# A change to a kernel

A Trainium2 kernel in raw Bass. Each change is traced through the code before it is run; then its result is given, and at the end why.

## The inputs

From the reference program:

~~~python
kernel_name = 'mk_vit_tower_cls_d1_tok_img768_r4_37ea9d'
~~~

The reference program's inputs, by name, type and shape:

~~~text
x: float32 [8, 3, 128, 128]
cls_tok: float32 [1, 1, 192]
L0_tok_patch_w: float32 [192, 3, 16, 16]
L0_tok_patch_b: float32 [192]
L0_tok_ln_g: float32 [192]
L0_tok_ln_b: float32 [192]
L0_tok_qkv_w: float32 [192, 576]
L0_tok_qkv_b: float32 [576]
L0_tok_proj_w: float32 [192, 192]
L0_tok_proj_b: float32 [192]
L0_tok_ff1_w: float32 [192, 768]
L0_tok_ff1_b: float32 [768]
L0_tok_ff2_w: float32 [768, 192]
L0_tok_ff2_b: float32 [192]
L0_attn_qkv_w: float32 [576, 192]
L0_attn_proj_w: float32 [192, 192]
L0_attn_proj_b: float32 [192]
L0_attn_rand_matrix: float32 [12, 16, 32]
L0_ffn_norm1_w: float32 [192]
L0_ffn_norm1_b: float32 [192]
L0_ffn_qkv_w: float32 [576, 192]
L0_ffn_qkv_b: float32 [576]
L0_ffn_proj_w: float32 [192, 192]
L0_ffn_proj_b: float32 [192]
L0_ffn_norm2_w: float32 [192]
L0_ffn_norm2_b: float32 [192]
L0_ffn_w_gate: float32 [192, 8]
L0_ffn_W1: float32 [8, 192, 768]
L0_ffn_b1: float32 [8, 768]
L0_ffn_W2: float32 [8, 768, 192]
L0_ffn_b2: float32 [8, 192]
~~~

## The kernel

This version passes the check below. Parts that the changes do not touch are left out, as marked.

~~~python
from contextlib import ExitStack
import numpy as np
import concourse.bass as bass
from concourse import mybir
F32 = mybir.dt.float32
F32R = mybir.dt.float32r
ALU = mybir.AluOpType
ACT = mybir.ActivationFunctionType
AXX = mybir.AxisListType.X
IMAGES = 8
PATCHES = 64
TOKENS = PATCHES + 1
D = 192
CH = 96
KC = D // CH
HEADS = 12
HD = D // HEADS
PAD = 32
HPC = 128 // PAD
HC = HEADS // HPC
HIDDEN = 768
FC = HIDDEN // 128
EXPERTS = 8
GROUPS = 2
GI = IMAGES // GROUPS
ALL = IMAGES * TOKENS
NG = GI * TOKENS
GATE_ROWS = 104
GATE_TILES = ALL // GATE_ROWS
EPS = 1e-5
DENOM_EPS = 1e-12
FEATURES = 2 * HD
SCALE = float(HD) ** -0.5
# ... lines 34 to 38 left out
def build_tower(nc, dram, out):
    ctx = ExitStack()
    with ctx:
        def sem(name):
            return ctx.enter_context(nc.semaphore(name))
        cursor = [-(-nc.sbuf_base // 64) * 64]
        def reserve(nbytes):
            at = cursor[0]
            cursor[0] += -(-nbytes // 64) * 64
            return at
        def place(name, shape, at, dt=F32):
            return nc.alloc_sbuf_tensor_at(name, shape, dt, offset=at)
        def own(name, shape, dt=F32):
            return place(name, shape, reserve(4 * int(np.prod(shape[1:]))), dt)
# ... lines 53 to 64 left out
        def vec(name, c=None):
            i = 2 * COLS96.index(name)
            return cols96[:, i:i + KC] if c is None else cols96[:, i + c:i + c + 1]
        def col(name, j):
            i = 0
            for n, w in COLS128:
                if n == name:
                    return cols128[:, i + j:i + j + 1]
                i += w
# ... lines 74 to 77 left out
        at_xc = reserve(4 * KC * ALL)
# ... lines 79 to 91 left out
        def tok_place(name, shape):
            t = place(name, shape, tok_off[0])
            tok_off[0] += 4 * int(np.prod(shape[1:]))
            return t
# ... lines 96 to 120 left out
        hg = place("hg", [128, FC, ALL], at_u)
        hh = place("hh", [128, FC, ALL], at_u + 4 * FC * ALL, F32R)
        hl = place("hl", [128, FC, ALL], at_u + 4 * 2 * FC * ALL, F32R)
# ... lines 124 to 132 left out
        w1f = own("w1f", [CH, KC, HIDDEN])
        w2f = own("w2f", [128, FC, D])
        n1, n2 = 4 * KC * HIDDEN, 4 * FC * D
        at_s = [reserve(2 * n1 + 2 * n2), at_s1]
        w1h = [place(f"w1h{s}", [CH, KC, HIDDEN], at_s[s], F32R) for s in range(2)]
        w1l = [place(f"w1l{s}", [CH, KC, HIDDEN], at_s[s] + n1, F32R) for s in range(2)]
        w2h = [place(f"w2h{s}", [128, FC, D], at_s[s] + 2 * n1, F32R) for s in range(2)]
        w2l = [place(f"w2l{s}", [128, FC, D], at_s[s] + 2 * n1 + n2, F32R) for s in range(2)]
        gate_b = [own(f"gate_b{s}", [128, ALL]) for s in range(2)]
        gh = place("gh", [128, ALL], at_xc)
        gates_T = place("gates_T", [EXPERTS, ALL], at_sq)
        outbuf = z
        xh = own("xh", [CH, KC, ALL], F32R)
        xl = own("xl", [CH, KC, ALL], F32R)
        logit = own("logit", [GATE_ROWS, GATE_TILES, EXPERTS])
        cmp_gt = own("cmp_gt", [GATE_ROWS, GATE_TILES, EXPERTS, EXPERTS])
        cmp_eq = own("cmp_eq", [GATE_ROWS, GATE_TILES, EXPERTS, EXPERTS])
        rank = own("rank", [GATE_ROWS, GATE_TILES * EXPERTS])
        gsum = own("gsum", [GATE_ROWS, GATE_TILES])
        gates = own("gates", [GATE_ROWS, GATE_TILES, EXPERTS])
        ps = ctx.enter_context(nc.psum_tensor("ps", [128, 8, 512], F32))
        gates_dram = nc.dram_tensor("gates_by_expert", [EXPERTS, ALL], F32, kind="Internal").ap()
        PS = FC // 2
# ... lines 156 to 169 left out
        consts_set = sem("consts_set")
# ... lines 171 to 225 left out
        perf_rden = sem("perf_rden")
        perf_odone = sem("perf_odone")
        xh_ready = sem("xh_ready")
        xl_ready = sem("xl_ready")
        gl_ready = sem("gl_ready")
        gchain = sem("gchain")
        gexp = sem("gexp")
        gt_ready = sem("gt_ready")
        gt_taken = sem("gt_taken")
        g_stored = sem("g_stored")
        g_loaded = [sem(f"g_loaded{s}") for s in range(2)]
        w1_loaded = sem("w1_loaded")
        w2_loaded = sem("w2_loaded")
        w1_hi = sem("w1_hi")
        w1_lo = sem("w1_lo")
        w2_hi = sem("w2_hi")
        w2_lo = sem("w2_lo")
        e1_ready = sem("e1_ready")
        e1_gelu = sem("e1_gelu")
        gated = sem("gated")
        h_hi = sem("h_hi")
        h_lo = sem("h_lo")
        hidden_read = sem("hidden_read")
        y_ready = sem("y_ready")
        base_ready = sem("base_ready")
# ... lines 251 to 253 left out
        def cols(g, tokens):
            return slice(g * GI * tokens, (g + 1) * GI * tokens)
        MEAN, VAR, PT0, VB, OB = (4, 5), (6, 7), 3, 5, 6
        KLB, PVB, KVB, POB = 0, 1, 2, 3
        @block.sync
        def _(sp):
            for i in range(PS):
                k = slice(2 * i, 2 * i + 2)
                sp.dma_start(patch_w[:, k], dram["patch_w"][:, k]).then_inc(loaded[f"patch_w{i}"], 16)
                sp.dma_start(patches[:, k], dram["patches"][:, k]).then_inc(loaded[f"patches{i}"], 16)
            for name, dst in loads:
                sp.dma_start(dst[:], dram[name]).then_inc(loaded[name], 16)
                if name == "tok_wo":
                    sp.dma_start(w1f[:], dram["w1"][0]).then_inc(w1_loaded, 16)
                    sp.dma_start(w2f[:], dram["w2"][0]).then_inc(w2_loaded, 16)
            sp.wait_ge(gt_taken, 2)
            sp.dma_start(gates_dram, gates_T[:]).then_inc(g_stored, 16)
            sp.wait_ge(g_stored, 16)
            sp.dma_start(gate_b[0][:], gates_dram[0:1, :].partition_broadcast(128)).then_inc(g_loaded[0], 16)
            def next_expert(u, s, row):
                sp.wait_ge(w1_lo, u)
                sp.dma_start(w1f[:], row(dram["w1"])).then_inc(w1_loaded, 16)
                sp.wait_ge(w2_lo, u)
                sp.dma_start(w2f[:], row(dram["w2"])).then_inc(w2_loaded, 16)
            def next_gates(u, s):
                sp.dma_start(gate_b[s][:], gates_dram[bass.ds(u, 1), :].partition_broadcast(128)
                             ).then_inc(g_loaded[s], 16)
            sp.dma_start(gate_b[1][:], gates_dram[1:2, :].partition_broadcast(128)).then_inc(g_loaded[1], 16)
            next_expert(1, 1, lambda w: w[1])
            with sp.Fori(0, (EXPERTS - 2) // 2) as i:
                for s in range(2):
                    u = 2 * i + (2 + s)
                    next_expert(u, s, lambda w: w[bass.ds(u, 1)].rearrange("o p k n -> (o p) k n"))
                    sp.wait_ge(gated, FC * (u - 1))
                    next_gates(u, s)
            for g in range(GROUPS):
                sp.wait_ge(out_ready, g + 1)
                sp.dma_start(out[:, :, cols(g, TOKENS)], outbuf[:, :, cols(g, TOKENS)]).then_inc(stored, 16)
            sp.wait_ge(stored, 16 * GROUPS)
        @block.gpsimd
        def _(pool):
            def copies(T, q_src, x_src, q_read, x_read, before):
                def one(b):
                    n = before + b
                    if not (isinstance(n, int) and n == 0):
                        pool.wait_ge(q_read, n)
                    nc.gpsimd.tensor_copy(q_img[:, :, 0:T], q_src[:, :, bass.ds(b * T, T)]).then_inc(q_copied, 1)
                    if not (isinstance(n, int) and n == 0):
                        pool.wait_ge(x_read, n)
                    nc.gpsimd.tensor_copy(x_img[:, :, 0:T], x_src[:, :, bass.ds(b * T, T)]).then_inc(x_copied, 1)
                one(0)
                with pool.Fori(1, IMAGES) as b:
                    one(b)
            def lo1(s, u):
                pool.wait_ge(w1_hi, u + 1)
                nc.gpsimd.tensor_tensor(w1l[s][:], w1f[:], w1h[s][:].bitcast(F32), ALU.subtract).then_inc(w1_lo, 1)
            def lo2(s, u):
                pool.wait_ge(w2_hi, u + 1)
                nc.gpsimd.tensor_tensor(w2l[s][:], w2f[:], w2h[s][:].bitcast(F32), ALU.subtract).then_inc(w2_lo, 1)
            pool.wait_ge(q_taken, GROUPS * HC)
            copies(PATCHES, qT, ffo, s_ready, v_ready, 0)
            lo1(0, 0)
            pool.wait_ge(f_done, 2 * GROUPS * HC)
            copies(TOKENS, fk, nrm, kl_ready, perf_vready, 0)
            pool.wait_ge(q_taken, 2 * GROUPS * HC)
            copies(TOKENS, qT, nrm, s_ready, v_ready, IMAGES)
            for g in range(GROUPS):
                c = cols(g, TOKENS)
                pool.wait_ge(xh_ready, g + 1)
                nc.gpsimd.tensor_tensor(xl[:, :, c], nrm[:, :, c], xh[:, :, c].bitcast(F32),
                                        ALU.subtract).then_inc(xl_ready, 1)
            def iteration(u, s, last=False):
                if not last:
                    lo1(1 - s, u + 1)
                lo2(s, u)
            iteration(0, 0)
            with pool.Fori(0, (EXPERTS - 2) // 2) as i:
                iteration(2 * i + 1, 1)
                iteration(2 * i + 2, 0)
            iteration(EXPERTS - 1, 1, last=True)
        @block.scalar
        def _(act):
# ... lines 336 to 350 left out
            def affine(ready, before, w, b, dst, done):
                for g in range(GROUPS):
                    act.wait_ge(ready, before + g + 1)
                    for c in range(KC):
                        last = nc.scalar.activation(dst[:, c, cols(g, TOKENS)], z[:, c, cols(g, TOKENS)],
                                                    ACT.Identity, scale=vec(w, c), bias=vec(b, c))
                    last.then_inc(done, 1)
            def gelus(f):
                for g in range(GROUPS):
                    for m in range(FC):
                        t = (f * GROUPS + g) * FC + m
                        act.wait_ge(ff1_ready, t + 1)
                        nc.scalar.activation(hid[:, m, cols(g, PATCHES)], ps[:, t % 4, 0:GI * PATCHES],
                                             ACT.Gelu_apprx_tanh, bias=col("tok_ff1_b", m)).then_inc(ff1_gelu, 1)
            def take_q(a, T, bias):
                for g in range(GROUPS):
                    for c in range(HC):
                        t = (a * GROUPS + g) * HC + c
                        act.wait_ge(q_ready, t + 1)
                        nc.scalar.activation(qT[:, c, cols(g, T)], ps[:, t % 2, 0:GI * T], ACT.Identity,
                                             bias=col(bias, c)).then_inc(q_taken, 1)
            def attention(a, T):
                def exp(b):
                    n = IMAGES * a + b
                    act.wait_ge(sub_done, n + 1)
                    act.wait_ge(pt_ready, n)
                    nc.scalar.activation(eprob[0:T, :, 0:T], prob[0:T, :, 0:T], ACT.Exp,
                                         scale=SCALE).then_inc(exp_done, 1)
                def take_v(b):
                    n = IMAGES * a + b
                    act.wait_ge(v_ready, n + 1)
                    nc.scalar.copy(vpad[0:T, :, 0:HD],
                                   ps[0:T, VB, 0:D].rearrange("p (h d) -> p h d", d=HD)).then_inc(v_taken, 1)
                def take_pt(b):
                    n = IMAGES * a + b
                    act.wait_ge(pt_ready, n + 1)
                    half = HEADS // 2
                    for j in range(2):
                        last = nc.scalar.copy(
                            probT[0:T, half * j:half * (j + 1), 0:T],
                            ps[0:T, PT0 + j, 0:half * T].rearrange("p (h t) -> p h t", t=T))
                    last.then_inc(pt_taken, 1)
                def reciprocal(b):
                    n = IMAGES * a + b
                    act.wait_ge(den_ready, n + 1)
                    nc.scalar.activation(lden[:, :, 0:T], den[:, :, 0:T], ACT.Ln).then_inc(den_log, 1)
                    act.wait_ge(den_log, n + 1)
                    nc.scalar.activation(rden[:, :, 0:T], lden[:, :, 0:T], ACT.Exp,
                                         scale=-1.0).then_inc(rden_ready, 1)
# ... lines 400 to 408 left out
            def exp_and_log():
                nc.scalar.preload_act_table_set("natural_log_exp_and_others")
            exp_and_log()
            act.wait_ge(loaded["cols96"], 16)
            for g in range(GROUPS):
# ... lines 414 to 418 left out
                last.then_inc(tokx_ready, 1)
            act.wait_ge(consts_set, 2)
            layernorm(0, PATCHES)
            act.wait_ge(loaded["cols128"], 16)
# ... lines 423 to 428 left out
            act.wait_ge(w1_loaded, 16)
            nc.scalar.copy(w1h[0][:], w1f[:]).then_inc(w1_hi, 1)
            layernorm(1, TOKENS)
            for g in range(GROUPS):
# ... lines 433 to 445 left out
            def take_kv(b):
                act.wait_ge(kv_ready, b + 1)
                for j in range(HPC):
                    r = slice(PAD * j, PAD * (j + 1))
                    last = nc.scalar.activation(
                        kvbd[r, :, r], ps[r, KVB, 0:HC * 128].rearrange("p (c n) -> p c n", c=HC)[:, :, r],
                        ACT.Copy, scale=1.0 / FEATURES)
                last.then_inc(kv_taken, 1)
            def key_features(b):
                act.wait_ge(kl_ready, b + 1)
                nc.scalar.activation(kfeat[:], ps[0:TOKENS, KLB, 0:HC * 128], ACT.Exp).then_inc(kf_done, 1)
                act.wait_ge(perf_vready, b + 1)
                nc.scalar.copy(vpad[:, :, 0:HD],
                               ps[0:TOKENS, PVB, 0:D].rearrange("p (h d) -> p h d", d=HD)
                               ).then_inc(perf_vtaken, 1)
# ... lines 461 to 480 left out
            def hi1(s, u):
                act.wait_ge(w1_loaded, 16 * (u + 1))
                nc.scalar.copy(w1h[s][:], w1f[:]).then_inc(w1_hi, 1)
            def hi2(s, u):
                act.wait_ge(w2_loaded, 16 * (u + 1))
                nc.scalar.copy(w2h[s][:], w2f[:]).then_inc(w2_hi, 1)
            def rounded(u, m):
                t = FC * u + m
                act.wait_ge(gated, t + 1)
                nc.scalar.copy(hh[:, m, :], gh[:]).then_inc(h_hi, 1)
            def gelu(u, m):
                t = FC * u + m
                act.wait_ge(e1_ready, t + 1)
                p = 2 * (m % 2)
                first = sum(w for _, w in COLS128[:7])
                nc.scalar.activation(hg[:, m, :].rearrange("p (g t) -> p g t", g=GROUPS), ps[:, p:p + 2, 0:NG],
                                     ACT.Gelu, bias=cols128[:, bass.ds(first + t, 1)]).then_inc(e1_gelu, 1)
            def iteration(u, s, first=False, last=False):
                for m in range(FC):
                    if not first:
                        rounded(u - 1, m)
                    gelu(u, m)
                    if m == 1 and not last:
                        hi1(1 - s, u + 1)
                    if m == 3:
                        hi2(s, u)
            iteration(0, 0, first=True)
            with act.Fori(0, (EXPERTS - 2) // 2) as i:
                iteration(2 * i + 1, 1)
                iteration(2 * i + 2, 0)
            iteration(EXPERTS - 1, 1, last=True)
            for m in range(FC):
                if m == FC - 1:
                    act.wait_ge(hidden_read, 1)
                rounded(EXPERTS - 1, m)
        @block.vector
        def _(dve):
            def layernorm(n, T, src, wait_src, dst=None):
                for g in range(GROUPS):
                    c, v = cols(g, T), GROUPS * n + g + 1
                    wait_src(g)
                    dve.wait_ge(ln_mean, v)
                    mean = ps[0:CH, MEAN[g], 0:GI * T].unsqueeze(1).to_broadcast([CH, KC, GI * T])
                    nc.vector.tensor_tensor(xc[:, :, c], src[:, :, c], mean, ALU.subtract).then_inc(ln_xc, 1)
                for g in range(GROUPS):
# ... lines 526 to 528 left out
                    r = rstd[:, c].unsqueeze(1).to_broadcast([CH, KC, GI * T])
                    nc.vector.tensor_tensor((dst or z)[:, :, c], xc[:, :, c], r, ALU.mult).then_inc(ln_z, 1)
            def take_k(a, T, bias):
                for g in range(GROUPS):
                    for c in range(HC):
                        t = (a * GROUPS + g) * HC + c
                        dve.wait_ge(k_ready, t + 1)
                        nc.vector.scalar_tensor_tensor(
                            kbd[:, c, :, cols(g, T)],
                            ps[:, 2 + t % 2, 0:GI * T].unsqueeze(1).to_broadcast([128, HPC, GI * T]),
                            col(bias, c),
                            headmask[:].unsqueeze(2).to_broadcast([128, HPC, GI * T]),
                            ALU.add, ALU.mult).then_inc(k_taken, 1)
            shuffle = [HD + i % HD for i in range(PAD)]
            def attention(a, T):
                first = IMAGES * a
                def centre(n):
                    dve.wait_ge(s_ready, n + 1)
                    sc = ps[0:T, 0:HC, 0:HPC * T].rearrange("p c (h t) -> p c h t", t=T)
                    nc.vector.tensor_reduce(rowmax[0:T, :].rearrange("p (c h) -> p c h", c=HC), sc,
                                            AXX, ALU.max).then_inc(max_ready, 1)
                    dve.wait_ge(max_ready, n + 1)
                    dve.wait_ge(exp_done, n)
                    m = rowmax[0:T, :].rearrange("p (c h) -> p c h", c=HC).unsqueeze(3).to_broadcast(
                        [T, HC, HPC, T])
                    nc.vector.tensor_tensor(
                        prob[0:T, :, 0:T].rearrange("p (c h) t -> p c h t", c=HC), sc, m,
                        ALU.subtract).then_inc(sub_done, 1)
                def normalise(n1):
                    dve.wait_ge(consts_set, 3)
                    dve.wait_ge(o_ready, n1)
                    o = ps[:, OB, 0:HC * T].rearrange("p (c t) -> p c t", t=T)
                    nc.vector.stream_shuffle(den[:, :, 0:T], o, shuffle).then_inc(den_ready, 1)
                    dve.wait_ge(rden_ready, n1)
                    nc.vector.tensor_tensor(oT[:, :, bass.ds((n1 - first - 1) * T, T)], o, rden[:, :, 0:T],
                                            ALU.mult).then_inc(o_done, 1)
                centre(first)
                centre(first + 1)
                with dve.Fori(first + 1, first + IMAGES - 1) as n:
                    centre(n + 1)
                    normalise(n)
                normalise(first + IMAGES - 1)
                normalise(first + IMAGES)
            def take_proj(p, T, fn):
                for g in range(GROUPS):
                    for m in range(KC):
                        dve.wait_ge(proj_ready, 4 * p + 2 * g + m + 1)
                        fn(m, cols(g, T), ps[0:CH, 4 + 2 * g + m, 0:GI * T]).then_inc(proj_taken, 1)
            def proj_bias(i, name):
                dve.wait_ge(pbe_ready, i + 1)
                nc.vector.tensor_tensor(proj_b_eff[:, i, :], ps[0:CH, 7, 0:KC], vec(name),
                                        ALU.add).then_inc(pbe_done, 1)
                dve.wait_ge(pbe_done, i + 1)
            nc.vector.memset(vpad[:], 1.0).then_inc(consts_set, 1)
            nc.vector.memset(eps_col[:], EPS).then_inc(consts_set, 1)
            nc.vector.memset(kvbd[:], 0.0).then_inc(consts_set, 1)
            dve.wait_ge(loaded["pos"], 16)
            dve.wait_ge(loaded["cols96"], 16)
            for c in range(KC):
                last = nc.vector.tensor_scalar(pos_b[:, c, :], pos[:, c, :], vec("tok_ln_b", c), None, ALU.add)
            last.then_inc(posb_ready, 1)
            layernorm(0, PATCHES, tokx, lambda g: dve.wait_ge(tokx_ready, g + 1))
            dve.wait_ge(posb_ready, 1)
            for g in range(GROUPS):
                c = cols(g, PATCHES)
# ... lines 594 to 600 left out
            def take_ff2(f, fn):
                for g in range(GROUPS):
                    for m in range(KC):
                        dve.wait_ge(ff2_ready, 4 * f + 2 * g + m + 1)
                        fn(g, m, cols(g, PATCHES), ps[0:CH, 4 + 2 * g + m, 0:GI * PATCHES]).then_inc(ff2_taken, 1)
# ... lines 606 to 614 left out
            nc.vector.tensor_copy(h_img[:, :, :, 0],
                                  vec("cls").unsqueeze(2).to_broadcast([CH, KC, IMAGES])).then_inc(cls_set, 1)
            take_ff2(1, lambda g, m, c, p: nc.vector.scalar_tensor_tensor(
                h_img[:, m, GI * g:GI * (g + 1), 1:TOKENS], p.rearrange("p (b t) -> p b t", t=PATCHES),
                vec("tok_ff2_b", m), x1[:, m, c].rearrange("p (b t) -> p b t", t=PATCHES),
                ALU.add, ALU.add))
            dve.wait_ge(cls_set, 1)
            layernorm(1, TOKENS, h, lambda g: dve.wait_ge(ff2_taken, 4 + 2 * (g + 1)), nrm)
            for g in range(GROUPS):
                for c in range(2 * HC):
                    t = 2 * HC * g + c
                    dve.wait_ge(f_lin, t + 1)
                    dst = fq if c < HC else fk
                    nc.vector.tensor_tensor(dst[:, c % HC, cols(g, TOKENS)], flin[:, t % 2, :],
                                            ps[:, t % 4, 0:NG], ALU.mult).then_inc(f_done, 1)
            with dve.Fori(1, IMAGES + 1) as n:
                dve.wait_ge(consts_set, 3)
                dve.wait_ge(perf_oready, n)
                o = ps[:, POB, 0:HC * TOKENS].rearrange("p (c t) -> p c t", t=TOKENS)
                nc.vector.stream_shuffle(den[:], o, shuffle).then_inc(perf_den, 1)
                dve.wait_ge(perf_den, n)
                nc.vector.tensor_scalar(rden[:], den[:], DENOM_EPS, None, ALU.max).then_inc(clamp_done, 1)
                dve.wait_ge(clamp_done, n)
                nc.vector.reciprocal(lden[:], rden[:]).then_inc(perf_rden, 1)
                dve.wait_ge(perf_rden, n)
                nc.vector.tensor_tensor(oT[:, :, bass.ds((n - 1) * TOKENS, TOKENS)], o, lden[:],
                                        ALU.mult).then_inc(perf_odone, 1)
            take_proj(1, TOKENS, lambda m, c, p: nc.vector.scalar_tensor_tensor(
                h[:, m, c], p, vec("perf_proj_b", m), h[:, m, c], ALU.add, ALU.add))
            layernorm(2, TOKENS, h, lambda g: dve.wait_ge(proj_taken, 4 + 2 * (g + 1)), x2)
            for g in range(GROUPS):
                c = cols(g, TOKENS)
                nc.vector.tensor_tensor(rstd2[:, c], ps[0:CH, VAR[g], 0:NG], rstd[:, c], ALU.mult
                                        ).then_inc(twice_half, 1)
                dve.wait_ge(twice_half, g + 1)
                nc.vector.tensor_tensor(rstd2[:, c], rstd2[:, c], rstd[:, c], ALU.mult).then_inc(twice_var, 1)
            for g in range(GROUPS):
                c = cols(g, TOKENS)
                dve.wait_ge(twice_rstd, g + 1)
                dve.wait_ge(ln_z, 2 * GROUPS + g + 1)
                nc.vector.tensor_tensor(z[:, :, c], x2[:, :, c],
                                        rstd2[:, c].unsqueeze(1).to_broadcast([CH, KC, NG]),
                                        ALU.mult).then_inc(twice_z, 1)
            take_k(1, TOKENS, "ffn_k_b")
            proj_bias(1, "ffn_proj_b")
            attention(1, TOKENS)
            take_proj(2, TOKENS, lambda m, c, p: nc.vector.scalar_tensor_tensor(
                xp[:, m, c], p, proj_b_eff[:, 1, m:m + 1], x2[:, m, c], ALU.add, ALU.add))
            layernorm(3, TOKENS, xp, lambda g: dve.wait_ge(proj_taken, 8 + 2 * (g + 1)))
            nc.vector.tensor_tensor(h[:], h[:], xp[:], ALU.add).then_inc(base_ready, 1)
            steps = [0]
            def step(ins):
                steps[0] += 1
                ins.then_inc(gchain, 1)
                dve.wait_ge(gchain, steps[0])
            TT, EE = GATE_TILES, EXPERTS
# ... lines 671 to 686 left out
            dve.wait_ge(gexp, 1)
            step(nc.vector.tensor_tensor(gates[:], gates[:], rank[:].rearrange("p (t e) -> p t e", e=EE), ALU.mult))
            step(nc.vector.tensor_reduce(gsum[:], gates[:], AXX, ALU.add))
            step(nc.vector.reciprocal(gsum[:], gsum[:]))
            step(nc.vector.tensor_tensor(gates[:], gates[:],
                                         gsum[:].unsqueeze(2).to_broadcast([GATE_ROWS, TT, EE]), ALU.mult))
            dve.wait_ge(gt_ready, 1)
            n = 4 * GATE_ROWS
            nc.vector.tensor_copy(gates_T[:, 0:n], ps[0:EE, 5, 0:n]).then_inc(gt_taken, 1)
            nc.vector.tensor_copy(gates_T[:, n:ALL], ps[0:EE, 6, 0:GATE_ROWS]).then_inc(gt_taken, 1)
            def iteration(u, s, turn):
                dve.wait_ge(g_loaded[s], 16 * (turn + 1))
                for m in range(FC):
                    t = FC * u + m
                    dve.wait_ge(e1_gelu, t + 1)
                    if not (isinstance(t, int) and t == 0):
                        dve.wait_ge(h_lo, t)
                    nc.vector.tensor_tensor(gh[:], hg[:, m, :], gate_b[s][:], ALU.mult).then_inc(gated, 1)
                    dve.wait_ge(h_hi, t + 1)
                    nc.vector.tensor_tensor(hl[:, m, :], gh[:], hh[:, m, :].bitcast(F32),
                                            ALU.subtract).then_inc(h_lo, 1)
            iteration(0, 0, 0)
            with dve.Fori(0, (EXPERTS - 2) // 2) as i:
                iteration(2 * i + 1, 1, i)
                iteration(2 * i + 2, 0, i + 1)
            iteration(EXPERTS - 1, 1, (EXPERTS - 2) // 2)
            dve.wait_ge(base_ready, 1)
            for g in range(GROUPS):
                for m in range(KC):
                    dve.wait_ge(y_ready, 2 * g + m + 1)
                    last = nc.vector.tensor_tensor(outbuf[:, m, cols(g, TOKENS)], h[:, m, cols(g, TOKENS)],
                                                   ps[0:CH, 4 + 2 * g + m, 0:NG], ALU.add)
                last.then_inc(out_ready, 1)
        @block.tensor
        def _(pe):
            def product(dst, pairs):
                for i, (lhsT, rhs) in enumerate(pairs):
                    last = nc.tensor.matmul(dst, lhsT, rhs, start=i == 0, stop=i == len(pairs) - 1)
                return last
            def layernorm(n, T, src, wait_src):
                for g in range(GROUPS):
                    wait_src(g)
                    product(ps[0:CH, MEAN[g], 0:GI * T],
                            [(mean_w[:], src[:, k, cols(g, T)]) for k in range(KC)]).then_inc(ln_mean, 1)
                for g in range(GROUPS):
                    pe.wait_ge(ln_sq, GROUPS * n + g + 1)
                    product(ps[0:CH, VAR[g], 0:GI * T],
                            [(mean_w[:], sq[:, k, cols(g, T)]) for k in range(KC)]).then_inc(ln_var, 1)
# ... lines 735 to 750 left out
            def queries_keys(a, blk, T, src, wait_src):
                for g in range(GROUPS):
                    wait_src(g)
                    for c in range(HC):
                        t = (a * GROUPS + g) * HC + c
                        if t >= 2:
                            pe.wait_ge(q_taken, t - 1)
                            pe.wait_ge(k_taken, t - 1)
                        for w, bank, done in ((wq, t % 2, q_ready), (wk, 2 + t % 2, k_ready)):
                            product(ps[:, bank, 0:GI * T],
                                    [(w[blk][:, k, c * 128:(c + 1) * 128], src[:, k, cols(g, T)])
                                     for k in range(KC)]).then_inc(done, 1)
            def value_bias(blk, name):
                for m in range(KC):
                    last = product(ps[0:CH, 7, m:m + 1],
                                   [(wo[blk][:, c, m * CH:(m + 1) * CH], col(name, c)) for c in range(HC)])
                last.then_inc(pbe_ready, 1)
            def values(b, k, T, blk, bank, taken, before, done):
                pe.wait_ge(x_copied, IMAGES * k + b + 1)
                if not (isinstance(b, int) and before + b == 0):
                    pe.wait_ge(taken, before + b)
                product(ps[0:T, bank, 0:D],
                        [(x_img[:, c, 0:T], wv[blk][:, c, :]) for c in range(KC)]).then_inc(done, 1)
            def attention(a, k, T, blk):
                first = IMAGES * a
                def scores(n):
                    pe.wait_ge(q_copied, n + IMAGES * (k - a) + 1)
                    if not (isinstance(n, int) and n == 0):
                        pe.wait_ge(sub_done, n)
                    for c in range(HC):
                        last = nc.tensor.matmul(
                            ps[0:T, c, 0:HPC * T].rearrange("p (h t) -> p h t", t=T),
                            q_img[:, c, 0:T], kbd[:, c, :, bass.ds((n - first) * T, T)], start=True, stop=True)
                    last.then_inc(s_ready, 1)
                def vals(n):
                    pe.wait_ge(x_copied, n + IMAGES * (k - a) + 1)
                    if not (isinstance(n, int) and n == 0):
                        pe.wait_ge(v_taken, n)
                    product(ps[0:T, VB, 0:D],
                            [(x_img[:, c, 0:T], wv[blk][:, c, :]) for c in range(KC)]).then_inc(v_ready, 1)
                def transposes(n):
                    have("ident")
                    pe.wait_ge(exp_done, n + 1)
                    if not (isinstance(n, int) and n == 0):
                        pe.wait_ge(pt_taken, n)
                    for i in range(HEADS):
                        j, o = divmod(i, HEADS // 2)
                        last = nc.tensor.transpose(ps[0:T, PT0 + j, o * T:(o + 1) * T], eprob[0:T, i, 0:T],
                                                   ident[0:T, 0:T])
                    last.then_inc(pt_ready, 1)
                def output_free(n1):
                    if not (isinstance(n1, int) and n1 == 1):
                        pe.wait_ge(o_done, n1 - 1)
                def weigh(n1):
                    pe.wait_ge(consts_set, 1)
                    pe.wait_ge(pt_taken, n1)
                    pe.wait_ge(v_taken, n1)
                    for i in range(HEADS):
                        c, j = divmod(i, HPC)
                        last = nc.tensor.matmul(ps[PAD * j:PAD * (j + 1), OB, c * T:(c + 1) * T],
                                                vpad[0:T, i, :], probT[0:T, i, 0:T], start=True, stop=True)
                    last.then_inc(o_ready, 1)
                def step(n, last=False):
                    if not last:
                        scores(n + 1)
                    output_free(n)
                    vals(n)
                    weigh(n)
                    transposes(n)
# ... lines 820 to 830 left out
            def project(blk, T, wait_src):
                for g in range(GROUPS):
                    wait_src(g)
                    for m in range(KC):
                        product(ps[0:CH, 4 + 2 * g + m, 0:GI * T],
                                [(wo[blk][:, c, m * CH:(m + 1) * CH], oT[:, c, cols(g, T)])
                                 for c in range(HC)]).then_inc(proj_ready, 1)
            def have(*names):
                for name in names:
                    pe.wait_ge(loaded[name], 16)
# ... lines 841 to 850 left out
            have("mean_w")
            layernorm(0, PATCHES, tokx, lambda g: pe.wait_ge(tokx_ready, g + 1))
            have("ff1_w", "ff2_w")
            feed_forward(0, id0, lambda g: pe.wait_ge(id0_ready, g + 1))
            have("tok_wq", "tok_wk", "tok_wv", "tok_wo", "ident", "cols128")
            queries_keys(0, "tok", PATCHES, ffo, lambda g: pe.wait_ge(ff2_taken, 2 * (g + 1)))
            value_bias("tok", "tok_v_b")
            attention(0, 0, PATCHES, "tok")
            project("tok", PATCHES, lambda g: pe.wait_ge(o_done, GI * (g + 1)))
            feed_forward(1, x1, lambda g: pe.wait_ge(proj_taken, 2 * (g + 1)))
            pe.wait_ge(cls_set, 1)
            layernorm(1, TOKENS, h, lambda g: pe.wait_ge(ff2_taken, 4 + 2 * (g + 1)))
            have("perf_wq", "perf_wk", "rand_w", "perf_wv", "perf_wo")
            for g in range(GROUPS):
# ... lines 865 to 881 left out
            def key_logits(b):
                pe.wait_ge(q_copied, IMAGES + b + 1)
                pe.wait_ge(kf_done, b)
                for c in range(HC):
                    last = nc.tensor.matmul(ps[0:TOKENS, KLB, c * 128:(c + 1) * 128], q_img[:, c, :],
                                            rand_w[:, c, :], start=True, stop=True)
                last.then_inc(kl_ready, 1)
            def perf_values(b):
                values(b, 1, TOKENS, "perf", PVB, perf_vtaken, 0, perf_vready)
            def keys_values(b):
                pe.wait_ge(kf_done, b + 1)
                pe.wait_ge(perf_vtaken, b + 1)
                for c in range(HC):
                    last = nc.tensor.matmul(ps[:, KVB, c * 128:(c + 1) * 128], kfeat[:, c * 128:(c + 1) * 128],
                                            vpad[:, c * HPC:(c + 1) * HPC, :], start=True, stop=True)
                last.then_inc(kv_ready, 1)
            def perf_out(b):
                pe.wait_ge(kv_taken, b + 1)
                if not (isinstance(b, int) and b == 0):
                    pe.wait_ge(perf_odone, b)
                for c in range(HC):
                    last = nc.tensor.matmul(ps[:, POB, c * TOKENS:(c + 1) * TOKENS], kvbd[:, c, :],
                                            qT[:, c, bass.ds(b * TOKENS, TOKENS)], start=True, stop=True)
                last.then_inc(perf_oready, 1)
# ... lines 906 to 909 left out
            def perf_step(b):
                keys_values(b)
                key_logits(b + 1)
                perf_values(b + 1)
                perf_out(b)
# ... lines 915 to 918 left out
            perf_out(IMAGES - 1)
            project("perf", TOKENS, lambda g: pe.wait_ge(perf_odone, GI * (g + 1)))
            layernorm(2, TOKENS, h, lambda g: pe.wait_ge(proj_taken, 4 + 2 * (g + 1)))
            have("ffn_wq", "ffn_wk", "ffn_wv", "ffn_wo", "w_gate", "b2")
            queries_keys(1, "ffn", TOKENS, nrm, lambda g: pe.wait_ge(aff, g + 1))
            value_bias("ffn", "ffn_v_b")
            attention(1, 2, TOKENS, "ffn")
            project("ffn", TOKENS, lambda g: pe.wait_ge(o_done, IMAGES + GI * (g + 1)))
            layernorm(3, TOKENS, xp, lambda g: pe.wait_ge(proj_taken, 8 + 2 * (g + 1)))
            pe.wait_ge(aff, 2 * GROUPS)
            for t in range(GATE_TILES):
                last = product(ps[0:GATE_ROWS, 4, t * EXPERTS:(t + 1) * EXPERTS],
                               [(nrm[:, k, t * GATE_ROWS:(t + 1) * GATE_ROWS], w_gate[:, k, :])
                                for k in range(KC)])
            last.then_inc(gl_ready, 1)
            def gates_by_expert():
                pe.wait_ge(gchain, 13)
                for t in range(GATE_TILES):
                    bank, o = (5, t * GATE_ROWS) if t < 4 else (6, 0)
                    last = nc.tensor.transpose(ps[0:EXPERTS, bank, o:o + GATE_ROWS], gates[:, t, :],
                                               ident[0:GATE_ROWS, 0:GATE_ROWS])
                last.then_inc(gt_ready, 1)
            def second_biases():
                pe.wait_ge(gt_taken, 2)
                for g in range(GROUPS):
                    for m in range(KC):
                        nc.tensor.matmul(ps[0:CH, 4 + 2 * g + m, 0:NG], b2[:, m * CH:(m + 1) * CH],
                                         gates_T[:, cols(g, TOKENS)], start=True, stop=False)
            def first_layer(u, s, m):
                t = FC * u + m
                if not (isinstance(t, int) and t < 2):
                    pe.wait_ge(e1_gelu, t - 1)
                p = 2 * (m % 2)
                w = slice(m * 128, (m + 1) * 128)
                for g in range(GROUPS):
                    c = cols(g, TOKENS)
                    last = product(ps[:, p + g, 0:NG],
                                   [pair for k in range(KC) for pair in
                                    ((w1h[s][:, k, w], xh[:, k, c]), (w1h[s][:, k, w], xl[:, k, c]),
                                     (w1l[s][:, k, w], xh[:, k, c]))])
                last.then_inc(e1_ready, 1)
            def second_layer(u, s, m, last_expert=False):
                pe.wait_ge(h_lo, FC * u + m + 1)
                for g in range(GROUPS):
                    c = cols(g, TOKENS)
                    for o in range(KC):
                        w = slice(o * CH, (o + 1) * CH)
                        dst = ps[0:CH, 4 + 2 * g + o, 0:NG]
                        end = last_expert and m == FC - 1
                        nc.tensor.matmul(dst, w2h[s][:, m, w], hh[:, m, c], start=False, stop=False)
                        nc.tensor.matmul(dst, w2h[s][:, m, w], hl[:, m, c], start=False, stop=False)
                        last = nc.tensor.matmul(dst, w2l[s][:, m, w], hh[:, m, c], start=False, stop=end)
                        if end:
                            last.then_inc(y_ready, 1)
                return last
            def iteration(u, s):
                pe.wait_ge(w1_lo, u + 1)
                for m in range(FC):
                    first_layer(u, s, m)
                    if m == 0:
                        pe.wait_ge(w2_lo, u)
                    last = second_layer(u - 1, 1 - s, m)
                return last
            pe.wait_ge(xl_ready, GROUPS)
            pe.wait_ge(w1_lo, 1)
            for m in range(FC):
                first_layer(0, 0, m)
                if m == 3:
                    gates_by_expert()
            second_biases()
            with pe.Fori(0, (EXPERTS - 2) // 2) as i:
                iteration(2 * i + 1, 1)
                iteration(2 * i + 2, 0)
            iteration(EXPERTS - 1, 1).then_inc(hidden_read, 1)
            pe.wait_ge(w2_lo, EXPERTS)
            for m in range(FC):
                second_layer(EXPERTS - 1, 1, m, last_expert=True)
def positions():
    p = np.arange(PATCHES, dtype=np.float32)[:, None]
    i = np.arange(D // 2, dtype=np.float32)[None, :]
    angle = (p / np.power(np.float32(10000.0), np.float32(2.0) * i / np.float32(D))).astype(np.float32)
    table = np.zeros((PATCHES, D), np.float32)
    table[:, 0::2] = np.sin(angle)
    table[:, 1::2] = np.cos(angle)
    return table
def layout(a):
    def rows(w, part):
        return w.reshape(-1, part, w.shape[-1]).transpose(1, 0, 2)
    def pad_cols(w, twice=False):
        out = np.zeros((D, HEADS, PAD), np.float32)
        out[:, :, :HD] = w.reshape(D, HEADS, HD)
        if twice:
            out[:, :, HD:] = w.reshape(D, HEADS, HD)
        return rows(out.reshape(D, HEADS * PAD), CH)
    def pad_rows(w):
        out = np.zeros((HEADS, PAD, D), np.float32)
        out[:, :HD] = w.reshape(HEADS, HD, D)
        return rows(out.reshape(HEADS * PAD, D), 128)
    def pad_vec(v):
        out = np.zeros((HEADS, PAD), np.float32)
        out[:, :HD] = v.reshape(HEADS, HD)
        return out.reshape(HC, 128).T
# ... lines 1021 to 1066 left out
def kernel(**inputs):
    import concourse.bacc as _bacc
    from concourse.bass_utils import run_bass_kernel_spmd as _run
    nc = _bacc.Bacc("TRN2", target_bir_lowering=False, num_devices=1)
    arrays, dram = {}, {}
    for name, v in layout({k: np.asarray(v) for k, v in inputs.items()}).items():
        arrays[f"in_{name}"] = v
        dram[name] = nc.dram_tensor(f"in_{name}", v.shape, F32, kind="ExternalInput").ap()
    out = nc.dram_tensor("out_tokens", (CH, KC, ALL), F32, kind="ExternalOutput").ap()
    build_tower(nc, dram, out)
    got = _run(nc, [arrays], core_ids=[0]).results[0]["out_tokens"]
    return np.ascontiguousarray(np.asarray(got).transpose(2, 1, 0).reshape(IMAGES, TOKENS, D))
~~~

## The check

Each version is built for the chip and then run in the instruction-level simulator with its race detector on. The run must end, and the outputs must be finite and agree with the reference within bounds. A version can fail by a data race, a semaphore race, a deadlock, NaN or inf, wrong values, a read of memory that it has not written, or a refusal by the build. The simulator fills memory that was never written with NaN and refuses most reads of bytes that still belong to an earlier tile.

## Change 1, to the kernel above

~~~diff
--- before.py
+++ after.py
@@ -139,8 +139,9 @@
         w2h = [place(f"w2h{s}", [128, FC, D], at_s[s] + 2 * n1, F32R) for s in range(2)]
         w2l = [place(f"w2l{s}", [128, FC, D], at_s[s] + 2 * n1 + n2, F32R) for s in range(2)]
         gate_b = [own(f"gate_b{s}", [128, ALL]) for s in range(2)]
-        gh = place("gh", [128, ALL], at_xc)
+        gh = [place(f"gh{j}", [128, ALL], at_xc + 4 * ALL * j) for j in range(2)]
         gates_T = place("gates_T", [EXPERTS, ALL], at_sq)
+        ones_row = own("ones_row", [1, 128])
         outbuf = z
         xh = own("xh", [CH, KC, ALL], F32R)
         xl = own("xl", [CH, KC, ALL], F32R)
@@ -232,6 +233,8 @@
         gexp = sem("gexp")
         gt_ready = sem("gt_ready")
         gt_taken = sem("gt_taken")
+        g0_ready = sem("g0_ready")
+        g0_taken = sem("g0_taken")
         g_stored = sem("g_stored")
         g_loaded = [sem(f"g_loaded{s}") for s in range(2)]
         w1_loaded = sem("w1_loaded")
@@ -269,7 +272,6 @@
             sp.wait_ge(gt_taken, 2)
             sp.dma_start(gates_dram, gates_T[:]).then_inc(g_stored, 16)
             sp.wait_ge(g_stored, 16)
-            sp.dma_start(gate_b[0][:], gates_dram[0:1, :].partition_broadcast(128)).then_inc(g_loaded[0], 16)
             def next_expert(u, s, row):
                 sp.wait_ge(w1_lo, u)
                 sp.dma_start(w1f[:], row(dram["w1"])).then_inc(w1_loaded, 16)
@@ -487,7 +489,7 @@
             def rounded(u, m):
                 t = FC * u + m
                 act.wait_ge(gated, t + 1)
-                nc.scalar.copy(hh[:, m, :], gh[:]).then_inc(h_hi, 1)
+                nc.scalar.copy(hh[:, m, :], gh[m % 2][:]).then_inc(h_hi, 1)
             def gelu(u, m):
                 t = FC * u + m
                 act.wait_ge(e1_ready, t + 1)
@@ -510,8 +512,8 @@
                 iteration(2 * i + 2, 0)
             iteration(EXPERTS - 1, 1, last=True)
             for m in range(FC):
-                if m == FC - 1:
-                    act.wait_ge(hidden_read, 1)
+                if m >= FC - 2:
+                    act.wait_ge(hidden_read, m - (FC - 3))
                 rounded(EXPERTS - 1, m)
         @block.vector
         def _(dve):
@@ -555,7 +557,7 @@
                         prob[0:T, :, 0:T].rearrange("p (c h) t -> p c h t", c=HC), sc, m,
                         ALU.subtract).then_inc(sub_done, 1)
                 def normalise(n1):
-                    dve.wait_ge(consts_set, 3)
+                    dve.wait_ge(consts_set, 4)
                     dve.wait_ge(o_ready, n1)
                     o = ps[:, OB, 0:HC * T].rearrange("p (c t) -> p c t", t=T)
                     nc.vector.stream_shuffle(den[:, :, 0:T], o, shuffle).then_inc(den_ready, 1)
@@ -581,6 +583,7 @@
                 dve.wait_ge(pbe_done, i + 1)
             nc.vector.memset(vpad[:], 1.0).then_inc(consts_set, 1)
             nc.vector.memset(eps_col[:], EPS).then_inc(consts_set, 1)
+            nc.vector.memset(ones_row[:], 1.0).then_inc(consts_set, 1)
             nc.vector.memset(kvbd[:], 0.0).then_inc(consts_set, 1)
             dve.wait_ge(loaded["pos"], 16)
             dve.wait_ge(loaded["cols96"], 16)
@@ -628,7 +631,7 @@
                     nc.vector.tensor_tensor(dst[:, c % HC, cols(g, TOKENS)], flin[:, t % 2, :],
                                             ps[:, t % 4, 0:NG], ALU.mult).then_inc(f_done, 1)
             with dve.Fori(1, IMAGES + 1) as n:
-                dve.wait_ge(consts_set, 3)
+                dve.wait_ge(consts_set, 4)
                 dve.wait_ge(perf_oready, n)
                 o = ps[:, POB, 0:HC * TOKENS].rearrange("p (c t) -> p c t", t=TOKENS)
                 nc.vector.stream_shuffle(den[:], o, shuffle).then_inc(perf_den, 1)
@@ -694,22 +697,32 @@
             n = 4 * GATE_ROWS
             nc.vector.tensor_copy(gates_T[:, 0:n], ps[0:EE, 5, 0:n]).then_inc(gt_taken, 1)
             nc.vector.tensor_copy(gates_T[:, n:ALL], ps[0:EE, 6, 0:GATE_ROWS]).then_inc(gt_taken, 1)
-            def iteration(u, s, turn):
-                dve.wait_ge(g_loaded[s], 16 * (turn + 1))
+            for g in range(GROUPS):
+                dve.wait_ge(g0_ready, g + 1)
+                nc.vector.tensor_copy(gate_b[0][:, cols(g, TOKENS)], ps[:, 4 + 3 * g, 0:NG]).then_inc(g0_taken, 1)
+            def gate(t, m, s):
+                dve.wait_ge(e1_gelu, t + 1)
+                nc.vector.tensor_tensor(gh[m % 2][:], hg[:, m, :], gate_b[s][:], ALU.mult).then_inc(gated, 1)
+            def iteration(u, s, turn, last=False):
                 for m in range(FC):
                     t = FC * u + m
-                    dve.wait_ge(e1_gelu, t + 1)
                     if not (isinstance(t, int) and t == 0):
                         dve.wait_ge(h_lo, t)
-                    nc.vector.tensor_tensor(gh[:], hg[:, m, :], gate_b[s][:], ALU.mult).then_inc(gated, 1)
+                    if m < FC - 1:
+                        gate(t + 1, m + 1, s)
+                    elif not last:
+                        dve.wait_ge(g_loaded[1 - s], 16 * (turn + 1))
+                        gate(t + 1, 0, 1 - s)
                     dve.wait_ge(h_hi, t + 1)
-                    nc.vector.tensor_tensor(hl[:, m, :], gh[:], hh[:, m, :].bitcast(F32),
+                    nc.vector.tensor_tensor(hl[:, m, :], gh[m % 2][:], hh[:, m, :].bitcast(F32),
                                             ALU.subtract).then_inc(h_lo, 1)
+            dve.wait_ge(g0_taken, GROUPS)
+            gate(0, 0, 0)
             iteration(0, 0, 0)
             with dve.Fori(0, (EXPERTS - 2) // 2) as i:
                 iteration(2 * i + 1, 1, i)
                 iteration(2 * i + 2, 0, i + 1)
-            iteration(EXPERTS - 1, 1, (EXPERTS - 2) // 2)
+            iteration(EXPERTS - 1, 1, 0, last=True)
             dve.wait_ge(base_ready, 1)
             for g in range(GROUPS):
                 for m in range(KC):
@@ -938,8 +951,13 @@
                     last = nc.tensor.transpose(ps[0:EXPERTS, bank, o:o + GATE_ROWS], gates[:, t, :],
                                                ident[0:GATE_ROWS, 0:GATE_ROWS])
                 last.then_inc(gt_ready, 1)
+            def first_gates():
+                pe.wait_ge(gt_taken, 2)
+                for g in range(GROUPS):
+                    nc.tensor.matmul(ps[:, 4 + 3 * g, 0:NG], ones_row[:], gates_T[0:1, cols(g, TOKENS)],
+                                     start=True, stop=True).then_inc(g0_ready, 1)
             def second_biases():
-                pe.wait_ge(gt_taken, 2)
+                pe.wait_ge(g0_taken, GROUPS)
                 for g in range(GROUPS):
                     for m in range(KC):
                         nc.tensor.matmul(ps[0:CH, 4 + 2 * g + m, 0:NG], b2[:, m * CH:(m + 1) * CH],
@@ -976,20 +994,26 @@
                 for m in range(FC):
                     first_layer(u, s, m)
                     if m == 0:
+                        if not isinstance(u, int):
+                            second_layer(u - 2, s, FC - 1)
+                        continue
+                    if m == 1:
                         pe.wait_ge(w2_lo, u)
-                    last = second_layer(u - 1, 1 - s, m)
-                return last
+                        if isinstance(u, int):
+                            second_biases()
+                    second_layer(u - 1, 1 - s, m - 1)
             pe.wait_ge(xl_ready, GROUPS)
             pe.wait_ge(w1_lo, 1)
             for m in range(FC):
                 first_layer(0, 0, m)
-                if m == 3:
+                if m == FC - 2:
                     gates_by_expert()
-            second_biases()
-            with pe.Fori(0, (EXPERTS - 2) // 2) as i:
+            first_gates()
+            iteration(1, 1)
+            with pe.Fori(1, EXPERTS // 2) as i:
+                iteration(2 * i, 0)
                 iteration(2 * i + 1, 1)
-                iteration(2 * i + 2, 0)
-            iteration(EXPERTS - 1, 1).then_inc(hidden_read, 1)
+            second_layer(EXPERTS - 2, 0, FC - 1).then_inc(hidden_read, 1)
             pe.wait_ge(w2_lo, EXPERTS)
             for m in range(FC):
                 second_layer(EXPERTS - 1, 1, m, last_expert=True)
~~~

### Trace

1. The diff, hunk by hunk.
   - `gh` becomes two tiles, at `at_xc` and `at_xc + 4*ALL`. `ones_row` [1,128] is new.
   - Semaphores `g0_ready` and `g0_taken` are new.
   - SP: the broadcast load of `gate_b[0]` for expert 0 goes.
   - ACT: `rounded` reads `gh[m % 2]`. The tail waits `hidden_read` at m = 4 and m = 5.
   - DVE: `consts_set` waits go from 3 to 4, with a new memset of `ones_row`. `gate_b[0]` is copied from banks 4 and 7. `gate(t+1)` is issued ahead of `hl` of t. The `g_loaded` wait moves.
   - PE: `first_gates` is new. `second_biases` waits `g0_taken` and moves into iteration 1. `second_layer` lags one more chunk. The loop becomes 1 to EXPERTS//2. `iteration` no longer returns, and `hidden_read` is incremented on `second_layer(EXPERTS - 2, 0, FC - 1)`.

2. Space for `gh`. `at_xc = reserve(4 * KC * ALL)` with KC = 2 and ALL = 520 gives 4160 bytes. Each `gh` takes 2080, so the second ends exactly at the end of the region. `ones_row` adds 512 bytes. The SBUF total rests on omitted lines and cannot be formed here.

3. Constants. DVE sets `vpad`, `eps_col`, `ones_row`, `kvbd`, in that order. ACT's `wait_ge(consts_set, 2)` precedes use of `eps_col`, still within the first two. DVE waits for 4 in `normalise`, well before it produces `gt_taken`. `first_gates` waits `gt_taken` 2, so the `ones_row` write is ordered before PE reads it.

4. Expert 0's gate row. The matmul has lhsT `ones_row` [1,128] and rhs `gates_T[0:1, ...]` [1,260], both fp32 starting at partition 0, into 260 columns of bank 4 or 7; this fits one bank. DVE copies banks 4 and 7 into `gate_b[0]`, increments `g0_taken`, and waits for 2 before `gate(0,0,0)`. Does `second_biases` overwrite banks 4 or 7 too early? It waits `g0_taken` GROUPS, which closes that. Bank 4's earlier gate logits are read on DVE before the gates exist, hence before `gt_taken`.

5. Gate loads. Does the `g_loaded` count still match after the expert 0 load is removed?
   - Iteration 0 waits `g_loaded[1]` for 16: expert 1's load.
   - Iteration 1 (turn 0) waits `g_loaded[0]` for 16: now expert 2's load is the first increment there.
   - Iteration 2 (turn 1) waits `g_loaded[1]` for 32: expert 3.
   - Iteration 6 (turn 3) waits `g_loaded[1]` for 64: expert 7, the fourth load into that slot.
   The loads themselves wait `gated >= FC*(u-1)`, so all gating by expert u-2 is done with the slot. The counts agree.

6. `gh` double buffering. `gate(t+1)` writes the slot used by chunk t-1. The preceding `dve.wait_ge(h_lo, t)` means that `hl` of t-1 has finished, and that in turn waited `h_hi` t, so ACT's rounding of t-1 has read it too. At m = 5, chunk 0 of the next expert uses slot 0, last used by m = 4: the parity holds since FC = 6 is even.

7. PE order. For u = 1: first(1,0); first(1,1), biases, second(0,0); ... first(1,5), second(0,4). The loop i = 1, 2, 3 covers u = 2 to 7. For u = 2: first(2,0), second(0,5) with slot s = 0, first(2,1), second(1,0), and so on. After u = 7, second(6,5) is issued, then second(7,0..5). Every chunk is issued once, and the biases open the banks before the first accumulation.

8. Can the added lag let weights be overwritten? `hi2(s,u)` rewrites `w2h[s]` after `gelu(u,3)`, which needs `first_layer(u,3)`; second(u-2,5) was issued before first(u,1). Matmuls complete in program order, as the Trainium skill states for TensorE, so that read has ended. `hi1(1-s,u+1)` follows `gelu(u,1)`, after first(u-1,5). Both are safe.

9. Can `hh` be overwritten early in the steady state? `rounded(u-1,m)` must follow second(u-2,m). For m = 0, ACT has passed `gelu(u-1,5)`, so first(u-1,5) and the earlier second(u-2,3) are done. For m = 1, first(u,0) is done, preceded by second(u-2,4). For m = 5, `gelu(u,4)` implies first(u,4), after second(u-2,5). All ordered. `hl` follows, as its write waits `h_hi`.

10. Does the earlier `gate` block anything in the loop? At u = 0, m = 5, `gate(6)` waits `e1_gelu` 7, from `gelu(1,0)`. ACT reaches it after `rounded(0,0)`, which needs `gated` 1, and PE's first(1,0) needs `e1_gelu` 5 only. At u = 1, `gate(12)` needs expert 2's gate load, which SP issues after `w2_lo` 2. That follows `hi2(1,1)`, after `gelu(1,3)`, which needs first(1,3) and thus second(0,1), i.e. `h_lo` 2. No cycle there; the same pattern repeats for later u.

11. The tail. FC = 6. ACT runs:
   `if m >= FC - 2: act.wait_ge(hidden_read, m - (FC - 3))`.
   At m = 4 the wait is for 4 - 3 = 1; at m = 5 it is for 5 - 3 = 2. The ordering wanted is clear: after `gelu(7,5)` only second(6,3) is known done, so chunks 4 and 5 each need a proof. Who increments `hidden_read`? The old `iteration(EXPERTS - 1, 1).then_inc(hidden_read, 1)` is removed. In the new text the increment stands only on
   `second_layer(EXPERTS - 2, 0, FC - 1).then_inc(hidden_read, 1)`.
   `iteration` has no `then_inc` and now returns nothing. The final loop's calls increment only `y_ready`. That one statement lies outside the `Fori`, so it runs once.

12. Could the increment be larger than 1, or attached to more than one instruction? `second_layer` does `return last`, one matmul, and the amount is 1. The final value of `hidden_read` is therefore 1.

13. Following the value. second(6,5) waits `h_lo` 42, which DVE reaches in expert 6, so `hidden_read` becomes 1. ACT passes m = 4 and performs `rounded(7,4)`. At m = 5 it waits for 2 indefinitely. `h_hi` stops at 47. DVE at t = 47 waits `h_hi` 48, so `h_lo` stops at 47. PE's `second_layer(7,1,5)` waits `h_lo` 48, so `y_ready` never rises. DVE never reaches `out_ready`, and SP waits on `out_ready` 1. No engine left can raise `hidden_read`.

14. Weighing. The tile placement, gate counts, double buffering and reordered accumulation all close on printed waits. The fault is certain on every schedule: a wait for 2 on a semaphore with a single increment of 1. No race or wrong operand was found that comes before it. Forecast: the run reaches the last chunk of the last expert and hangs there.

Verdict before the run: it deadlocks (chance of passing: 3 in 100).

### Result

The version deadlocked.

~~~text
DeadlockException: Deadlock detected!
simulate(): machine quiescent with 52 timeline(s) still parked — deadlock:
  core 0 I-1227: parked on SemWait { wait: SyncWait { sync_type: semaphore, id: 197, ant_name: Some("gt_ready"), wait_mode: sem_ge_imm, wait_value: Some(1), wait_reg: None }, receive_overhead_ns: 7 }
  core 0 I-170: parked on SemWait { wait: SyncWait { sync_type: semaphore, id: 198, ant_name: Some("gt_taken"), wait_mode: sem_ge_imm, wait_value: Some(2), wait_reg: None }, receive_overhead_ns: 0 }
  core 0 I-2349: parked on SemWait { wait: SyncWait { sync_type: semaphore, id: 211, ant_name: Some("e1_gelu"), wait_mode: sem_ge_imm, wait_value: Some(3), wait_reg: None }, receive_overhead_ns: 29 }
[cut]
~~~

## Trying a fix

The message parks DVE on `gt_ready` 1, SP on `gt_taken` 2 and PE on `e1_gelu` 3; the cut hides ACT. The wait for 3 is in `first_layer(0, 0, 4)`, where t - 1 = 3, and change 1 put `gates_by_expert()` behind it with `m == FC - 2`. ACT increments `e1_gelu` twice, then `hi1(1, 1)` waits `w1_loaded` 32. SP issues that load only after `gt_taken` 2, which DVE gives after `gt_ready`, so the four engines form a cycle. The transposes must precede chunk 4, as they did at m = 3, whose wait is for 2. Steps 11 to 13 found a second deadlock: `hidden_read` reaches 1, the tail waits for 2. The single increment follows second(6,4) and second(6,5), so one wait for 1 at m = 4 covers both chunks.

~~~diff
--- before.py
+++ after.py
@@ -513,6 +513,6 @@
             iteration(EXPERTS - 1, 1, last=True)
             for m in range(FC):
-                if m >= FC - 2:
-                    act.wait_ge(hidden_read, m - (FC - 3))
+                if m == FC - 2:
+                    act.wait_ge(hidden_read, 1)
                 rounded(EXPERTS - 1, m)
         @block.vector
@@ -1007,5 +1007,5 @@
             for m in range(FC):
                 first_layer(0, 0, m)
-                if m == FC - 2:
+                if m == 3:
                     gates_by_expert()
             first_gates()
~~~

At m = 3 PE needs only `e1_gelu` 2, which ACT gives before `hi1(1, 1)`, so the gates, SP's load and chunk 4 can follow in turn. In the tail second(6,5) needs `h_lo` 42, which no tail rounding feeds, so the wait for 1 ends and orders `hh` chunks 4 and 5. Neither edit adds space or an increment. The risk left is a tile overlap or a constants wait in left-out lines, since the later phases have not yet run. Chance of passing: 88 in 100.

The patched version passed the check.

The pass confirms that the two edits together end the deadlock; neither was run alone, and the patched version was not run on a chip. It cures both faults, but gives up the later place of the transposes and makes chunk 4 wait for second(6,5), where second(6,4) would do. "The transposes must precede chunk 4" is too strong: SP could issue expert 1's `w1` load before its `gt_taken` wait. "The message parks DVE" is inferred; the message names no engine.

## Why change 1 failed

The rule comes from the code: each queue stops at its unmet wait, and here the waits form a cycle. Before the change, `gates_by_expert()` stood ahead of the first PE wait that ACT could meet only after expert 1's load. A chip would hang too (not run), since no engine could raise these semaphores. For `hidden_read` the rule is that a wait cannot ask for more than all its increments add up to; the old single wait for 1 kept it.

The trace in hindsight. It reached the outcome by a wrong cause. Step 11 decided it: the `hidden_read` wait for 2 against one increment is a real second deadlock, but the run never gets there.

Step 10 is false: "PE's first(1,0) needs `e1_gelu` 5 only". `iteration(1, 1)` first waits `w1_lo` 2, and PE stands behind `first_gates()`, so behind `gt_taken` 2.

Step 13 is false for this run: "ACT passes m = 4"; it stops at `hi1(1, 1)`.

Step 14 is false: "the run reaches the last chunk of the last expert"; PE stops at chunk 4 of expert 0.

Step 1 goes "hunk by hunk" but leaves out the deciding line: its PE list does not name the move of `gates_by_expert()` from m = 3 to m = 4, and no later step follows it.

Step 4's remark on the gate logits rests on left-out lines.

To carry over. When a producer call moves later in an engine's queue, here `gates_by_expert()` by one chunk, follow every wait now ahead of it through the other engines' queues, including loads queued behind a wait on that producer's result.
